# A change to a kernel

A Trainium2 kernel in raw Bass. Each change is traced through the code before it is run; then its result is given, and at the end why.

## The inputs

From the reference program:

~~~python
kernel_name = 'mk_seq_postln_d1_jaxref_r8_6d6125'
~~~

The reference program's inputs, by name, type and shape:

~~~text
L0_attn_x: float32 [16, 512, 128]
L0_attn_w_qkv: float32 [384, 128]
L0_attn_w_proj: float32 [128, 128]
L0_attn_q_norm_w: float32 [8]
L0_attn_k_norm_w: float32 [8]
L0_ffn_w_q: float32 [2048, 128]
L0_ffn_keys: float32 [8, 32, 2, 128]
L0_ffn_expert_down: float32 [1024, 128]
L0_ffn_expert_up: float32 [1024, 128]
L0_ffn_norm_w: float32 [128]
~~~

## The kernel

This version passes the check below. Parts that the changes do not touch are left out, as marked.

~~~python
import concourse.bass as bass
from concourse import mybir
from contextlib import ExitStack
from itertools import islice
class Signal:
    def __init__(self, sem, per_batch, seed=0):
        self.sem, self.per_batch, self.seed = sem, per_batch, seed
    def value(self, b, n):
        assert self.seed + n >= 1 or (isinstance(b, int) and b * self.per_batch + self.seed + n >= 1)
        return b * self.per_batch + (self.seed + n)
def attention_then_peer_layer(nc, x, w_qkv, w_proj, q_norm_w, k_norm_w, w_q, keys, expert_down, expert_up,
                              norm_w, rope_table, out):
    fp32, bf16, fp16, u16, i32 = (
        mybir.dt.float32, mybir.dt.bfloat16, mybir.dt.float16, mybir.dt.uint16, mybir.dt.int32)
    ALU, ACT, AX = mybir.AluOpType, mybir.ActivationFunctionType, mybir.AxisListType
    P = 128
    BATCH, T, D = x.shape
    NT = T // P
    NH, HD = 16, 8
    NPAIR = NH // 2
    SLOTS = 8
    SCALE = float(HD) ** -0.5
    H, NK, TOPK = keys.shape[0], keys.shape[1], 8
    NEXP = expert_down.shape[0]
    NHI = NEXP // P
    NCAND = 20
    SAFE_SCORE = 64.0
    LN_EPS, RMS_EPS = 1e-5, 1e-6
    NEG = -1e30
    KC_AT = [0, 512, 1024, 896]
    PCOLS = 1280
    UNITS = 5 * 2
    NG = NH // 4
    ctx = ExitStack()
    with ctx:
        def sb(name, shape, dt):
            return ctx.enter_context(nc.sbuf_tensor(name, shape, dt))
        def pb(name):
            return ctx.enter_context(nc.psum_tensor(name, [P, 512], fp32))
        def sem(name):
            return ctx.enter_context(nc.semaphore(name))
        ident = sb("ident", [P, P], fp32)
        ident_b = sb("ident_b", [P, P], bf16)
        causal = sb("causal", [P, P], bf16)
        cand_no = sb("cand_no", [P, NCAND, TOPK], u16)
        wqkvT = sb("wqkvT", [P, 3 * D], fp32)
        wprojT = sb("wprojT", [P, D], fp32)
        simW = sb("simW", [P, 2, H, NK], fp32)
        downT = sb("downT", [P, NEXP], fp32)
        up = sb("up", [P, NHI, D], fp32)
        normw = sb("normw", [P, 1], fp32)
        far = sb("far", [P, 1], i32)
        cosw = sb("cosw", [P, NT, 2, HD], fp32)
        sinw = sb("sinw", [P, NT, 2, HD], fp32)
        spare_out = sb("spare_out", [1, 2], fp32)
        xa = sb("xa", [P, NT, D], fp32)
        xr = sb("xr", [P, NT, D], fp32)
        xT = sb("xT", [P, T], fp32)
        qk_a = sb("qk_a", [P, 2, 2, NH, HD], fp32)
        qk_n = sb("qk_n", [P, 2, 2, NH, HD], fp32)
        qk_u = sb("qk_u", [P, 2, 2, NH, HD], fp32)
        AT_NORM2, AT_QK, AT_NORM1 = slice(0, NT), slice(NT, NT + 64), slice(NT + 64, NT + 64 + 2 * NT)
        qk_ms = sb("qk_ms", [P, 64 + 3 * NT], fp32)
        qk_rs = sb("qk_rs", [P, 64 + 3 * NT], fp32)
        qk_t = sb("qk_t", [P, 64 + 3 * NT], fp32)
        stack = sb("stack", [P, 2, 2, NH, SLOTS, HD], bf16)
        qT = sb("qT", [P, NPAIR, T], bf16)
        kT = [sb("kT_even", [P, NPAIR, T], bf16), sb("kT_odd", [P, NPAIR, T], bf16)]
        vp = sb("vp", [P, NT, NH, HD + 1], fp32)
        prob = sb("prob", [P, 4, PCOLS], fp32)
        xn = sb("xn", [P, T], fp32)
        rden = sb("rden", [P, NT, 4], fp32)
        r2 = sb("r2", [P, NT, D], fp32)
        o = r2[:, :, :].rearrange("p t (h d) -> p t h d", h=NH)
        r1 = xr
        stats = sb("stats", [P, NT, 6], fp32)
        mv = [sb("mv1", [P, NT, 2], fp32), sb("mv2", [P, NT, 2], fp32)]
        var, rs = (a[:, AT_NORM1].rearrange("p (i t) -> p i t", i=2) for a in (qk_ms, qk_rs))
        shift1 = sb("shift1", [P, NT], fp32)
        shift2 = sb("shift2", [P, NT], fp32)
        y_new = sb("y_new", [P, NT, D], fp32)
        y = sb("y", [P, NT, D], fp32)
        yi = sb("yi", [P, NT, D], fp32)
        oT = oTn = yi[:, :, :].rearrange("p t d -> p (t d)")
        sims = sb("sims", [P, 2, 2, H, NK], fp32)
        topv = sb("topv", [P, NT, 2, H, TOPK], fp32)
        topi = sb("topi", [P, NT, 2, H, TOPK], u16)
        i12 = sb("i12", [P, 2, H, TOPK], fp16)
        candv = sb("candv", [P, 2, H, NCAND], fp32)
        cande = sb("cande", [P, 2, H, NCAND], fp16)
        fsel = sb("fsel", [P, NT, H, TOPK], fp32)
        psel = sb("psel", [P, 2, H, TOPK], u16)
        gat = sb("gat", [P, 2, H, NCAND, TOPK], fp16)
        qk_r = gat[:, :, :, :, :].rearrange("p a h c k -> p (a h c k)").bitcast(fp32)[:, 0:512]\
            .rearrange("p (s t h d) -> p s t h d", s=2, t=2, h=NH)
        esel = sb("esel", [P, NT, H * TOPK], fp32)
        elo = esel[:, :, :].rearrange("p t k -> p (t k)").bitcast(u16).rearrange("p (a t c) -> p a t c", a=2, c=2)
        ehi = sb("ehi", [P, 2, P, 2], u16)
        wpart = sb("wpart", [P, 3, 2, P, 2], bf16)
        lo_no = sb("lo_no", [P, P], u16)
        hi_no = sb("hi_no", [P, 2 * NHI], u16)
# ... lines 102 to 124 left out
        S = [pb("S0"), pb("S1")]
        OV = pb("OV")
        A = pb("A")
        F = [pb("F0"), pb("F1")]
        G = [pb("G0"), pb("G1")]
        def stacked(bank):
            return bank[:, :].bitcast(bf16).rearrange("p (j t) -> p j t", j=NPAIR)
        w_loaded, const_done, zero_done = sem("w_loaded"), sem("const_done"), sem("zero_done")
        set_tr, set_ev, set_mm, set_w = sem("set_tr"), sem("set_ev"), sem("set_mm"), sem("set_w")
        waits_passed = sem("waits_passed")
        ROOT_STEPS = 11
        def signal(name, per_batch, seed=0):
            return Signal(sem(name), per_batch, seed)
# ... lines 138 to 154 left out
        qT_done = signal("qT_done", NT)
        kT_done = signal("kT_done", NT)
        s_ready = signal("s_ready", NG * UNITS)
        exp_done = signal("exp_done", NG * UNITS, 2)
        pv_done = signal("pv_done", NG, 1)
# ... lines 160 to 197 left out
        A_USES = [(f"o{g}", [(o_done, g + 1)]) for g in range(NG)]
        A_USES += [("oTn", [(oTn_done, 1)]), ("proj", [(ln1, 1)])]
        C_USES = [("xT", [(xT_done, 1)])]
        C_USES += [(f"qkv{t}", [(v_done, t + 1)]) for t in range(NT)]
        for t in range(NT):
            C_USES += [(f"Q{t}", [(qT_done, t + 1)]), (f"K{t}", [(kT_done, t + 1)])]
        F_USES = [("xn", [(xn_done, 1)])]
        F_USES += [(f"sims{t}", [(sims_done, t + 1)]) for t in range(NT)]
        F_USES += [("sel", [(dec, 2)])]
        F_USES += [(f"hid{c}", [(hid_done, c + 1)]) for c in range(NHI)]
        def pass_wait(eng):
            eng.sem_inc(waits_passed, 1)
        def number(uses, use):
            return [name for name, _ in uses].index(use)
        def wait_read(eng, b, uses, i):
            for s, n in uses[i][1]:
                eng.wait_ge(s.sem, s.value(b, n - s.per_batch if i < 0 else n))
        def a_filled(b, use):
            return a_ready.value(b, number(A_USES, use) + 1)
        def wait_a_empty(eng, b, use):
            wait_read(eng, b, A_USES, number(A_USES, use) - 1)
        def bank_c(use):
            return S[number(C_USES, use) % 2]
        def c_filled(b, use):
            return c_ready.value(b, number(C_USES, use) + 1)
        def wait_c_empty(eng, b, use):
            i = number(C_USES, use) - 2
            if i < 0:
                eng.wait_ge(exp_done.sem, exp_done.value(b, 0))
            else:
                wait_read(eng, b, C_USES, i)
        def bank_f(use):
            return F[number(F_USES, use) % 2]
        def f_filled(b, use):
            return f_ready.value(b, number(F_USES, use) + 1)
        def wait_f_empty(eng, b, use):
            wait_read(eng, b, F_USES, number(F_USES, use) - 2)
        SCORES = [[(0, 0, 0)], [(0, 1, 0), (0, 3, 384)], [(0, 2, 0), (1, 2, 256)],
                  [(1, 0, 0)], [(1, 1, 0), (1, 3, 384)]]
        SIMS_UNIT = 4
        SELECTION_STEP = 34
        WEIGHT_STEPS = list(range(1, 9)) + list(range(13, 29))
        block = ctx.enter_context(nc.Block())
        @block.sync
        def _(sp):
            loads = [
# ... lines 244 to 249 left out
                (normw[:, :], norm_w.rearrange("(p a) -> p a", a=1)),
                (qkw[:, 0, :], q_norm_w.rearrange("(a n) -> a n", a=1).to_broadcast([P, HD])),
                (qkw[:, 1, :], k_norm_w.rearrange("(a n) -> a n", a=1).to_broadcast([P, HD])),
                (rope[:, :, :, :], rope_table.rearrange("(t p) c d -> p t c d", p=P)),
            ]
            for dst, src in loads:
                sp.dma_start(dst, src).then_inc(w_loaded, 16)
            def load_xa(b):
                sp.dma_start(xa[:, :, :], x[b].rearrange("(t p) d -> p t d", p=P)).then_inc(xa_loaded.sem, 16)
            def load_xr(b):
                sp.dma_start(xr[:, :, :], x[b].rearrange("(t p) d -> p t d", p=P)).then_inc(xr_loaded.sem, 16)
            def store(b):
                sp.wait_ge(out_ready.sem, out_ready.value(b, 1))
                sp.dma_start(out[b].rearrange("(t p) d -> p t d", p=P), r2[:, :, :]).then_inc(out_stored.sem, 16)
            def next_xa(b):
                sp.wait_ge(c_ready.sem, c_filled(b, "xT"))
                load_xa(b + 1)
            def next_xr(b):
                sp.wait_ge(ln1.sem, ln1.value(b, ln1.per_batch))
                load_xr(b + 1)
# ... lines 270 to 285 left out
        def _(pool):
            pool.memset(ident[:, :], 0.0).then_inc(zero_done, 1)
            pool.memset(ident_b[:, :], 0.0).then_inc(zero_done, 1)
            pool.memset(causal[:, :], 0.0).then_inc(zero_done, 1)
            pool.wait_ge(zero_done, 3)
            for m in (ident, ident_b):
                pool.affine_select(out=m[:, :], in_=m[:, :], compare_op=ALU.not_equal, fill=1.0, base=0,
                                   pattern=[[-1, P]], channel_multiplier=1).then_inc(const_done, 1)
            pool.affine_select(out=causal[:, :], in_=causal[:, :], compare_op=ALU.is_ge, fill=NEG, base=0,
                               pattern=[[1, P]], channel_multiplier=-1).then_inc(const_done, 1)
            pool.iota(cand_no[:, :, :], pattern=[[1, NCAND], [0, TOPK]], base=0, channel_multiplier=0).then_inc(const_done, 1)
            pool.iota(lo_no[:, :], pattern=[[1, P]], base=0, channel_multiplier=0).then_inc(const_done, 1)
            for i in range(2):
                rows, own, other = slice(64 * i, 64 * i + 64), slice(NHI * i, NHI * i + NHI), slice(NHI - NHI * i, 2 * NHI - NHI * i)
                pool.wait_ge(const_done, 5 + 2 * i)
                pool.iota(hi_no[rows, own], pattern=[[P, NHI]], base=0, channel_multiplier=0).then_inc(const_done, 1)
                pool.wait_ge(const_done, 6 + 2 * i)
                pool.iota(hi_no[rows, other], pattern=[[0, NHI]], base=NEXP, channel_multiplier=0).then_inc(const_done, 1)
            pool.wait_ge(const_done, 9)
            def rotate(b, half):
                pool.wait_ge(qn_done.sem, qn_done.value(b, half + 1))
                pool.wait_ge(stack_done.sem, stack_done.value(b, half))
                for i in range(2):
                    for dst, tab in ((qk_a, cosw), (qk_u, sinw)):
                        w = tab[:, 2 * half + i].unsqueeze(2).to_broadcast([P, 2, NH, HD])
                        pool.tensor_tensor(dst[:, :, i], qk_n[:, :, i], w, ALU.mult).then_inc(rope_done.sem, 1)
                pool.wait_ge(rope_done.sem, rope_done.value(b, 4 * half + 4))
                a, u, r = (x[:, :, :, :, :].rearrange("p s t h d -> p (s t h) d") for x in (qk_a, qk_u, qk_r))
                pool.tensor_tensor(r[:, :, 0:4], a[:, :, 0:4], u[:, :, 4:8], ALU.subtract).then_inc(rot_done.sem, 1)
                pool.tensor_tensor(r[:, :, 4:8], a[:, :, 4:8], u[:, :, 0:4], ALU.add).then_inc(rot_done.sem, 1)
            def split(b, half):
                st = stack[:, :, :, :, :, :].rearrange("p s t h c d -> p (s t h) c d")
                u, r = (x[:, :, :, :, :].rearrange("p s t h d -> p (s t h) d") for x in (qk_u, qk_r))
                pool.wait_ge(first_done.sem, first_done.value(b, half + 1))
                pool.tensor_tensor(u, r, st[:, :, 2, :], ALU.subtract).then_inc(rest_done.sem, 1)
                pool.wait_ge(second_done.sem, second_done.value(b, half + 1))
                pool.tensor_tensor(st[:, 0:32, 4, :], u[:, 0:32], st[:, 0:32, 5, :], ALU.subtract)
                pool.tensor_tensor(st[:, 32:64, 0, :], u[:, 32:64], st[:, 32:64, 5, :], ALU.subtract)\
                    .then_inc(stack_done.sem, 1)
            def candidates(b, t):
# ... lines 326 to 333 left out
                for dst, one, two in ((candv, topv[:, t, 0], topv[:, t, 1]), (cande, i12[:, 0], i12[:, 1])):
                    c = dst[:, t % 2]
                    pool.tensor_tensor(c[:, :, 0:8], one[:, :, 0:1].to_broadcast([P, H, 8]), two, ALU.add)
                    pool.tensor_tensor(c[:, :, 8:12], one[:, :, 1:2].to_broadcast([P, H, 4]), two[:, :, 0:4],
                                       ALU.add)
                    pool.tensor_tensor(c[:, :, 12:16].rearrange("p h (a b) -> p h a b", a=2),
                                       one[:, :, 2:4].unsqueeze(3).to_broadcast([P, H, 2, 2]),
                                       two[:, :, 0:2].unsqueeze(2).to_broadcast([P, H, 2, 2]), ALU.add)
                    last = pool.tensor_tensor(c[:, :, 16:20], one[:, :, 4:8],
                                              two[:, :, 0:1].to_broadcast([P, H, 4]), ALU.add)
                last.then_inc(cand_done.sem, 1)
            def gather(b, t):
                pool.wait_ge(hotc_done.sem, hotc_done.value(b, t + 1))
                g = gat[:, t % 2]
                pool.tensor_tensor(g, g, cande[:, t % 2].unsqueeze(3).to_broadcast([P, H, NCAND, TOPK]), ALU.mult)\
                    .then_inc(gat_done.sem, 1)
                pool.wait_ge(gat_done.sem, gat_done.value(b, 2 * t + 1))
                pool.tensor_tensor(g[:, :, 0:10], g[:, :, 0:10], g[:, :, 10:20], ALU.add)\
                    .then_inc(gat_done.sem, 1)
            def keep_rows(b):
                pool.wait_ge(ln1.sem, ln1.value(b, ln1.per_batch))
                pool.wait_ge(ln2.sem, ln2.value(b, 1 - ln2.per_batch))
                pass_wait(pool)
                pool.tensor_copy(y[:, :, :], y_new[:, :, :]).then_inc(kept.sem, 1)
            def iteration(b, late, older, nxt):
# ... lines 359 to 367 left out
                if nxt is not None:
                    for half in range(2):
                        rotate(nxt, half)
                        split(nxt, half)
                if late is not None:
                    keep_rows(late)
# ... lines 374 to 382 left out
        def _(act):
            act.wait_ge(w_loaded, 160)
            spare_in = normw[0:1, 0:1]
            def normed(b):
                act.wait_ge(f_ready.sem, f_filled(b, "xn"))
                bank = bank_f("xn")
                act.activation(xn[:, :], bank[:, :], ACT.Copy, scale=normw[:, 0:1]).then_inc(xn_done.sem, 1)
            def similarities(b, t):
                act.wait_ge(f_ready.sem, f_filled(b, f"sims{t}"))
                act.wait_ge(top1_done.sem, top1_done.value(b, t - 1))
                bank = bank_f(f"sims{t}")
                act.activation(sims[:, t % 2].rearrange("p s h k -> p (s h k)"), bank[:, :], ACT.Copy)\
                    .then_inc(sims_done.sem, 1)
            def hidden(b, c):
                act.wait_ge(f_ready.sem, f_filled(b, f"hid{c}"))
                bank = bank_f(f"hid{c}")
                act.activation(hid[:, c, :], bank[:, :], ACT.Gelu).then_inc(hid_done.sem, 1)
            def taken_qkv(b, t):
                act.wait_ge(c_ready.sem, c_filled(b, f"qkv{t}"))
                bank = bank_c(f"qkv{t}")
                act.wait_ge(rot_done.sem, rot_done.value(b, t // 2 * 2))
                sides = bank[:, 0:2 * D].rearrange("p (s h d) -> p s h d", s=2, h=NH)
                act.activation(qk_a[:, :, t % 2], sides, ACT.Square)
                act.activation(qk_n[:, :, t % 2], sides, ACT.Copy).then_inc(sq_done.sem, 1)
                act.activation(vp[:, t, :, 0:HD], bank[:, 2 * D:3 * D].rearrange("p (h d) -> p h d", h=NH), ACT.Copy)\
                    .then_inc(v_done.sem, 1)
            def first_parts(b, half):
                st = stack[:, :, :, :, :, :].rearrange("p s t h c d -> p (s t h) c d")
                r = qk_r[:, :, :, :, :].rearrange("p s t h d -> p (s t h) d").unsqueeze(2)\
                    .to_broadcast([P, 64, 3, HD])
                act.wait_ge(rot_done.sem, rot_done.value(b, 2 * half + 2))
                act.activation(st[:, 0:32, 0:3, :], r[:, 0:32], ACT.Copy)
                act.activation(st[:, 32:64, 2:5, :], r[:, 32:64], ACT.Copy).then_inc(first_done.sem, 1)
            def second_parts(b, half):
                st = stack[:, :, :, :, :, :].rearrange("p s t h c d -> p (s t h) c d")
                u = qk_u[:, :, :, :, :].rearrange("p s t h d -> p (s t h) d").unsqueeze(2)\
                    .to_broadcast([P, 64, 2, HD])
                act.wait_ge(rest_done.sem, rest_done.value(b, half + 1))
                act.activation(st[:, 0:32, 3:6:2, :], u[:, 0:32], ACT.Copy)
                act.activation(st[:, 32:64, 1:6:4, :], u[:, 32:64], ACT.Copy).then_inc(second_done.sem, 1)
            def transposed(b, t):
                act.wait_ge(c_ready.sem, c_filled(b, f"Q{t}"))
                act.activation(qT[:, :, t * P:(t + 1) * P], stacked(bank_c(f"Q{t}")), ACT.Copy)\
                    .then_inc(qT_done.sem, 1)
                act.wait_ge(c_ready.sem, c_filled(b, f"K{t}"))
                src = stacked(bank_c(f"K{t}"))
                act.activation(kT[0][0:64, :, t * P:(t + 1) * P], src[0:64], ACT.Copy)
                act.activation(kT[1][64:128, :, t * P:(t + 1) * P], src[64:128], ACT.Copy).then_inc(kT_done.sem, 1)
            def exps(b, g, units):
                act.wait_ge(pv_done.sem, pv_done.value(b, g))
                for u in units:
                    n = g * UNITS + u
                    act.wait_ge(s_ready.sem, s_ready.value(b, n + 1))
                    h = 2 * (u // 5)
                    src = S[n % 2][:, :]
                    if u % 5 == 2:
                        dst = prob[:, h:h + 2, KC_AT[2]:KC_AT[2] + 256]
                        src = src.rearrange("p (h n) -> p h n", h=2)
                    else:
                        h, at = (h + u % 5 // 3, 0 if u % 5 in (0, 3) else 512)
                        dst = prob[:, h, at:at + 512]
                    act.activation(dst, src, ACT.Exp, scale=SCALE).then_inc(exp_done.sem, 1)
            def attended(b, g):
                act.wait_ge(pv_done.sem, pv_done.value(b, g + 1))
                if g:
                    act.wait_ge(a_ready.sem, a_filled(b, f"o{g - 1}"))
                act.activation(oT, OV[:, :], ACT.Copy).then_inc(oT_done.sem, 1)
            def norm1_rows(b):
                act.wait_ge(shift1_done.sem, shift1_done.value(b, 1))
                act.wait_ge(kept.sem, kept.value(b, 0))
                for t in range(NT):
                    last = act.activation(y_new[:, t, :], r1[:, t, :], ACT.Identity, scale=rs[:, 0, t:t + 1],
                                          bias=shift1[:, t:t + 1])
                last.then_inc(ln1.sem, 1)
            def norm2_rows(b):
                act.wait_ge(shift2_done.sem, shift2_done.value(b, 1))
                for t in range(NT):
                    last = act.activation(r2[:, t, :], r2[:, t, :], ACT.Identity, scale=qk_rs[:, t:t + 1],
                                          bias=shift2[:, t:t + 1])
                last.then_inc(out_ready.sem, 1)
            def iteration(b, late, older, oldest, nxt):
# ... lines 464 to 480 left out
                if nxt is not None:
                    act.wait_ge(c_ready.sem, c_filled(nxt, "xT"))
                    act.activation(xT[:, :], bank_c("xT")[:, :], ACT.Copy).then_inc(xT_done.sem, 1)
                    taken_qkv(nxt, 0)
                    taken_qkv(nxt, 1)
                if b is not None:
                    act.wait_ge(a_ready.sem, a_filled(b, "oTn"))
                    act.activation(oTn, A[:, :], ACT.Copy).then_inc(oTn_done.sem, 1)
                if late is not None:
                    act.activation(spare_out[:, 0:1], spare_in[:, :], ACT.Gelu)
# ... lines 491 to 528 left out
            norm2_rows(BATCH - 1)
        @block.tensor
        def _(pe):
            pe.wait_ge(w_loaded, 160)
            pe.wait_ge(const_done, 9)
            raw = ([wqkv_raw[:, g, :] for g in range(3)] + [wproj_raw] + [down_raw[:, g, :] for g in range(8)]
                   + [keys_raw[:, c, s, :] for s in range(2) for c in range(2)])
            for bank, quad in zip((S[0], S[1], OV, A), range(4)):
                for i in range(4):
                    last = nc.tensor.transpose(bank[:, i * P:(i + 1) * P], raw[4 * quad + i], ident[:, :])
                last.then_inc(set_tr, 1)
            pe.wait_ge(set_ev, 4)
            for s in range(2):
                for h in range(H):
                    col = (s * H + h) * NK
                    last = nc.tensor.matmul(G[0][:, col:col + NK], wq_raw[:, 2 * h + s, :],
                                            keysT[:, col:col + NK], start=True, stop=True)
            last.then_inc(set_mm, 1)
            pe.wait_ge(set_w, 1)
            pe.wait_ge(bound_steps, 5)
            far_scores = pe.value_load(far[0:1, 0:1], min_val=0, max_val=1)
            def transpose_x(b):
                pe.wait_ge(xa_loaded.sem, xa_loaded.value(b, 16))
                wait_c_empty(pe, b, "xT")
                for t in range(NT):
                    last = nc.tensor.transpose(bank_c("xT")[:, t * P:(t + 1) * P], xa[:, t, :], ident[:, :])
                last.then_inc(c_ready.sem, 1)
            def project_qkv(b, t):
                if t == 0:
                    pe.wait_ge(xT_done.sem, xT_done.value(b, 1))
                wait_c_empty(pe, b, f"qkv{t}")
                nc.tensor.matmul(bank_c(f"qkv{t}")[:, 0:3 * D], xT[:, t * P:(t + 1) * P], wqkvT[:, :], start=True, stop=True)\
                    .then_inc(c_ready.sem, 1)
            def transpose_stack(b, t):
                pe.wait_ge(stack_done.sem, stack_done.value(b, t // 2 + 1))
                for side, use in enumerate("QK"):
                    wait_c_empty(pe, b, f"{use}{t}")
                    st = stack[:, side, t % 2].rearrange("p (j h) s d -> p j (h s d)", h=2)
                    for j in range(NPAIR):
                        last = nc.tensor.transpose(stacked(bank_c(f"{use}{t}"))[:, j, :], st[:, j, :], ident_b[:, :])
                    last.then_inc(c_ready.sem, 1)
            def shift_by_maxima(b):
                pe.wait_ge(kT_done.sem, kT_done.value(b, NT))
                wait_a_empty(pe, b, "o0")
                for t in range(NT):
                    keys_up_to = (t + 1) * P
                    for h in range(NH):
                        n = t * NH + h
                        if n:
                            pe.wait_ge(peak_done.sem, peak_done.value(b, n))
                        nc.tensor.matmul(A[:, 0:keys_up_to], qT[:, h // 2, t * P:keys_up_to],
                                         kT[h % 2][:, h // 2, 0:keys_up_to], start=True, stop=False,
                                         skip_group_check=True)
                        nc.tensor.matmul(A[:, t * P:keys_up_to], causal[:, :], ident_b[:, :], start=False,
                                         stop=True, skip_group_check=True).then_inc(peak_ready.sem, 1)
                pe.wait_ge(peak_done.sem, peak_done.value(b, NT * NH))
                for t in range(NT):
                    pe.wait_ge(shift_steps.sem, shift_steps.value(b, 1 + 4 * (t + 1)))
                    if t:
                        pe.wait_ge(shift_added.sem, shift_added.value(b, t))
                    st = shift.rearrange("p (j h) c d -> p j (h c d)", h=2)
                    for j in range(NPAIR):
                        last = nc.tensor.transpose(stacked(A)[:, j, :], st[:, j, :], ident_b[:, :])
                    last.then_inc(shift_turned.sem, 1)
                pe.wait_ge(shift_added.sem, shift_added.value(b, NT))
            def scores(b, g, units):
                if g == 0:
                    pe.wait_ge(kT_done.sem, kT_done.value(b, NT))
                for u in units:
                    n = g * UNITS + u
                    pe.wait_ge(exp_done.sem, exp_done.value(b, n - 1))
                    j = 2 * g + u // 5
                    bank = S[n % 2]
                    for half, kc, col in SCORES[u % 5]:
                        pe_k = kT[half][:, j, kc * P:(kc + 1) * P]
                        nc.tensor.matmul(bank[:, col:col + T - kc * P], pe_k, qT[:, j, kc * P:T],
                                         start=True, stop=False, skip_group_check=True)
                        last = nc.tensor.matmul(bank[:, col:col + P], ident_b[:, :], causal[:, :],
                                                start=False, stop=True, skip_group_check=True)
                    last.then_inc(s_ready.sem, 1)
            def attend(b, g):
                pe.wait_ge(exp_done.sem, exp_done.value(b, (g + 1) * UNITS))
                pe.wait_ge(oT_done.sem, oT_done.value(b, g))
                if g == 0:
                    pe.wait_ge(ln2.sem, ln2.value(b, 1 - 3 * ln2.per_batch))
                for kc in range(NT):
                    for i in range(4):
                        last = nc.tensor.matmul(
                            OV[32 * i:32 * i + HD + 1, kc * P:T], vp[:, kc, 4 * g + i, :],
                            prob[:, i, KC_AT[kc]:KC_AT[kc] + T - kc * P], start=(kc == 0), stop=(kc == NT - 1),
                            skip_group_check=True)
                last.then_inc(pv_done.sem, 1)
            def transpose_o(b, g):
                pe.wait_ge(oT_done.sem, oT_done.value(b, g + 1))
                wait_a_empty(pe, b, f"o{g}")
                for t in range(NT):
                    last = nc.tensor.transpose(A[:, t * P:(t + 1) * P], oT[:, t * P:(t + 1) * P], ident[:, :])
                last.then_inc(a_ready.sem, 1)
            def turn_outputs(b):
                pe.wait_ge(o_done.sem, o_done.value(b, NG))
                wait_a_empty(pe, b, "oTn")
                for t in range(NT):
                    last = nc.tensor.transpose(A[:, t * P:(t + 1) * P],
                                               o[:, t].rearrange("p h d -> p (h d)"), ident[:, :])
                last.then_inc(a_ready.sem, 1)
            def project_out(b):
                pe.wait_ge(oTn_done.sem, oTn_done.value(b, 1))
                wait_a_empty(pe, b, "proj")
                for t in range(NT):
                    last = nc.tensor.matmul(A[:, t * P:(t + 1) * P], oTn[:, t * P:(t + 1) * P], wprojT[:, :],
                                            start=True, stop=True)
                last.then_inc(a_ready.sem, 1)
            def project_similarities(b, t):
                bank = bank_f(f"sims{t}")
                wait_f_empty(pe, b, f"sims{t}")
                pe.wait_ge(xn_done.sem, xn_done.value(b, 1))
                nc.tensor.matmul(bank[:, :], xn[:, t * P:(t + 1) * P],
                                 simW[:, :, :, :].rearrange("p s h k -> p (s h k)"), start=True, stop=True)\
                    .then_inc(f_ready.sem, 1)
            def transpose_yi(b):
                bank = bank_f("xn")
                pe.wait_ge(yi_done.sem, yi_done.value(b, 1))
                wait_f_empty(pe, b, "xn")
                for t in range(NT):
                    last = nc.tensor.transpose(bank[:, t * P:(t + 1) * P], yi[:, t, :], ident[:, :])
                last.then_inc(f_ready.sem, 1)
            def hidden_products(b):
                for c in range(NHI):
                    bank = bank_f(f"hid{c}")
                    wait_f_empty(pe, b, f"hid{c}")
                    nc.tensor.matmul(bank[:, :], downT[:, c * P:(c + 1) * P], xn[:, :], start=True, stop=True)\
                        .then_inc(f_ready.sem, 1)
            def transpose_selection(b):
                bank = bank_f("sel")
                pe.wait_ge(esel_done.sem, esel_done.value(b, NT))
                wait_f_empty(pe, b, "sel")
                for pair in range(2):
                    two = slice(2 * pair, 2 * pair + 2)
                    nc.tensor.transpose(bank[:, pair * P:(pair + 1) * P],
                                        esel[:, two, :].rearrange("p t k -> p (t k)"), ident[:, :])
                    last = nc.tensor.transpose(bank[:, (2 + pair) * P:(3 + pair) * P],
                                               fsel[:, two].rearrange("p t h k -> p (t h k)"), ident[:, :])
                last.then_inc(f_ready.sem, 1)
            def weights(b, part):
                chunk, quarter = part // 4, part % 4
                pair, bank = chunk // 4, G[chunk % 2]
                if part % 8 == 0:
                    pe.wait_ge(hot_done.sem, hot_done.value(b, part // 8 + 1))
                if quarter == 0:
                    pe.wait_ge(g_free.sem, g_free.value(b, chunk - 1))
                for i in range(8 * quarter, 8 * quarter + 8):
                    t = chunk % 4 * 32 + i
                    for w_part in range(3):
                        last = nc.tensor.matmul(bank[:, 16 * i:16 * i + 16], onehot[:, pair, t, :],
                                                whot[:, t, w_part, :],
                                                start=(w_part == 0), stop=(w_part == 2))
                if quarter == 3:
                    last.then_inc(g_ready.sem, 1)
            def expert_outputs(b):
                pe.wait_ge(g_free.sem, g_free.value(b, 8))
                batches = min(3, BATCH - b) if isinstance(b, int) else 3
                pe.wait_ge(oT_done.sem, oT_done.value(b, NG * batches))
                for t in range(NT):
                    for c in range(NHI):
                        last = nc.tensor.matmul(OV[:, t * P:(t + 1) * P], hid[:, c, t * P:(t + 1) * P],
                                                up[:, c, :], start=(c == 0), stop=(c == NHI - 1))
                last.then_inc(ffn_ready.sem, 1)
# ... lines 696 to 737 left out
                    transpose_stack(nxt, 2)
                if late is not None:
                    for part in range(0, 4):
                        weights(late, part)
                if nxt is not None:
                    transpose_stack(nxt, 3)
                if late is not None:
                    for part in range(4, 8):
                        weights(late, part)
                if nxt is not None and shifted:
                    shift_by_maxima(nxt)
            def layer(shifted):
                iteration(None, None, None, 0, shifted)
                iteration(0, None, None, 1, shifted)
                iteration(1, 0, None, 2, shifted)
                with nc.Fori(2, BATCH - 1, engines=bass.OrderedEngineSet([pe.engine]), hint_back_edge=True) as b:
                    iteration(b, b - 1, b - 2, b + 1, shifted)
                iteration(BATCH - 1, BATCH - 2, BATCH - 3, None, shifted)
                iteration(None, BATCH - 1, BATCH - 2, None, shifted)
                iteration(None, None, BATCH - 1, None, shifted)
            with pe.If(far_scores == 0):
                layer(False)
            with pe.If(far_scores != 0):
                layer(True)
        @block.vector
        def _(dve):
            for s in seeded:
                dve.sem_inc(s.sem, s.seed)
            spare = (SLOTS - 2) * HD
            rows = stack[:, :, :, :, :, :].rearrange("p s t h c d -> p s (t h) (c d)")
            dve.memset(rows[:, 0, :, spare:], 0.0)
            dve.memset(rows[:, 1, :, spare + 3:], 0.0)
            dve.memset(rows[:, 1, :, spare:spare + 3], 1.0)
            dve.memset(kT[0][64:128, :, :], 0.0)
            dve.memset(kT[1][0:64, :, :], 0.0)
            dve.memset(vp[:, :, :, HD:HD + 1], 1.0)
            dve.wait_ge(w_loaded, 160)
            for tab, k in ((cosw, 0), (sinw, 1)):
                for s in range(2):
                    for half in range(2):
                        dve.scalar_tensor_tensor(
                            tab[:, :, s, 4 * half:4 * half + 4], rope[:, :, k, :], float(HD) ** 0.5,
                            qkw[:, s, 4 * half:4 * half + 4].unsqueeze(1).to_broadcast([P, NT, 4]),
                            ALU.mult, ALU.mult)
            dve.tensor_tensor(qkw_sq, qkw, qkw, ALU.mult).then_inc(bound_steps, 1)
            dve.wait_ge(bound_steps, 1)
            dve.tensor_tensor(pair_sq, qkw_sq[:, :, 0:4], qkw_sq[:, :, 4:8], ALU.max).then_inc(bound_steps, 1)
            dve.wait_ge(bound_steps, 2)
            dve.tensor_tensor(score_sq, pair_sq[:, 0, :], pair_sq[:, 1, :], ALU.mult).then_inc(bound_steps, 1)
            dve.wait_ge(bound_steps, 3)
            dve.tensor_reduce(most_sq, score_sq, AX.X, ALU.max).then_inc(bound_steps, 1)
            dve.wait_ge(bound_steps, 4)
            dve.tensor_scalar(far[:, :], most_sq, (SAFE_SCORE / (SCALE * HD)) ** 2, None, ALU.is_gt)\
                .then_inc(bound_steps, 1)
            dve.wait_ge(bound_steps, 5)
            far_scores = dve.value_load(far[0:1, 0:1], min_val=0, max_val=1)
            dve.wait_ge(set_tr, 4)
            dve.tensor_copy(wqkvT[:, :], S[0][:, 0:3 * P])
            dve.tensor_copy(wprojT[:, :], S[0][:, 3 * P:4 * P]).then_inc(set_ev, 1)
            dve.tensor_copy(downT[:, 0:512], S[1][:, :]).then_inc(set_ev, 1)
            dve.tensor_copy(downT[:, 512:1024], OV[:, :]).then_inc(set_ev, 1)
            dve.tensor_copy(keysT, A[:, :]).then_inc(set_ev, 1)
            dve.wait_ge(set_mm, 1)
            dve.tensor_copy(simW[:, :, :, :].rearrange("p s h k -> p (s h k)"), G[0][:, :]).then_inc(set_w, 1)
            def inverse_root(x, y, t, steps, b, n, beside=()):
                los = iter(beside)
                def step(instruction):
                    instruction.then_inc(steps.sem, 1)
                    for lo in islice(los, 1):
                        one_hot(lo)
# ... lines 808 to 818 left out
                dve.wait_ge(steps.sem, steps.value(b, n + ROOT_STEPS))
            def squares_summed(b, half):
                groups = qk_a[:, :, :, :, :].rearrange("p s t h d -> p (s t h) d")
                dve.wait_ge(sq_done.sem, sq_done.value(b, 2 * half + 2))
                dve.tensor_reduce(qk_ms[:, AT_QK], groups, AX.X, ALU.add).then_inc(ms_done.sem, 1)
                dve.wait_ge(ms_done.sem, ms_done.value(b, half + 1))
                dve.tensor_scalar(qk_ms[:, AT_QK], qk_ms[:, AT_QK], HD * RMS_EPS, None, ALU.add)\
                    .then_inc(qroot.sem, 1)
            def roots(b, half, cols, beside):
                n = half * (1 + ROOT_STEPS)
                dve.wait_ge(qroot.sem, qroot.value(b, n + 1))
                inverse_root(qk_ms[:, cols], qk_rs[:, cols], qk_t[:, cols], qroot, b, n + 1, beside)
            def normalise(b, half):
                groups = qk_n[:, :, :, :, :].rearrange("p s t h d -> p (s t h) d")
                dve.tensor_tensor(groups, groups, qk_rs[:, AT_QK].unsqueeze(2).to_broadcast([P, 64, HD]),
                                  ALU.mult).then_inc(qn_done.sem, 1)
            def shift_by_maxima(b):
# ... lines 836 to 843 left out
                for t in range(NT):
# ... lines 845 to 857 left out
                    dve.wait_ge(shift_turned.sem, shift_turned.value(b, t + 1))
                    qt = qT[:, :, t * P:(t + 1) * P]
                    dve.tensor_tensor(qt, qt, stacked(A), ALU.add).then_inc(shift_added.sem, 1)
            def normalise_o(b, g):
                if g == 0:
                    dve.wait_ge(out_stored.sem, out_stored.value(b, -32))
                dve.wait_ge(a_ready.sem, a_filled(b, f"o{g}"))
                heads = A[:, :].rearrange("p (t h c) -> p t h c", t=NT, h=4)
                dve.reciprocal(rden[:, :, :], heads[:, :, :, HD]).then_inc(rden_done.sem, 1)
                dve.wait_ge(rden_done.sem, rden_done.value(b, g + 1))
                dve.tensor_tensor(o[:, :, 4 * g:4 * g + 4, :], heads[:, :, :, 0:HD],
                                  rden[:, :, :].unsqueeze(3).to_broadcast([P, NT, 4, HD]), ALU.mult)\
                    .then_inc(o_done.sem, 1)
            def moments(src, i, steps, b):
                dve.wait_ge(steps.sem, steps.value(b, 1))
                for t in range(NT):
                    last = dve.bn_stats(stats[:, t, :], src[:, t, :])
                last.then_inc(steps.sem, 1)
                dve.wait_ge(steps.sem, steps.value(b, 2))
                pass_wait(dve)
                for t in range(NT):
                    last = dve.bn_aggr(mv[i][:, t, :], stats[:, t, :])
                last.then_inc(steps.sem, 1)
                dve.wait_ge(steps.sem, steps.value(b, 3))
            def norm1_moments(b):
                dve.wait_ge(a_ready.sem, a_filled(b, "proj"))
                dve.wait_ge(xr_loaded.sem, xr_loaded.value(b, 16))
                dve.tensor_tensor(r1[:, :, :].rearrange("p t d -> p (t d)"), A[:, :],
                                  xr[:, :, :].rearrange("p t d -> p (t d)"), ALU.add).then_inc(ln1.sem, 1)
                moments(r1, 0, ln1, b)
                dve.tensor_scalar(var[:, 0, :], mv[0][:, :, 1], LN_EPS, None, ALU.add)
                dve.tensor_scalar(var[:, 1, :], mv[0][:, :, 1], 1.0 + RMS_EPS, RMS_EPS * LN_EPS,
                                  ALU.mult, ALU.add).then_inc(ln1.sem, 1)
                dve.wait_ge(ln1.sem, ln1.value(b, 4))
            def norm1_root(b):
                inverse_root(qk_ms[:, AT_NORM1], qk_rs[:, AT_NORM1], qk_t[:, AT_NORM1], root_alone,
                             b - (BATCH - 1), 0)
            def norm1(b):
                for t in range(NT):
                    last = dve.tensor_scalar(yi[:, t, :], r1[:, t, :], mv[0][:, t, 0:1], rs[:, 1, t:t + 1],
                                             ALU.subtract, ALU.mult)
                last.then_inc(yi_done.sem, 1)
                dve.scalar_tensor_tensor(shift1[:, :], mv[0][:, :, 0], -1.0, rs[:, 0, :], ALU.mult, ALU.mult)\
                    .then_inc(shift1_done.sem, 1)
            def norm2(b):
                dve.wait_ge(ffn_ready.sem, ffn_ready.value(b, 1))
                dve.wait_ge(out_stored.sem, out_stored.value(b, 0))
                dve.wait_ge(kept.sem, kept.value(b, 1))
                dve.tensor_tensor(r2[:, :, :].rearrange("p t d -> p (t d)"), OV[:, :],
                                  y[:, :, :].rearrange("p t d -> p (t d)"), ALU.add).then_inc(ln2.sem, 1)
                moments(r2, 1, ln2, b)
                dve.tensor_scalar(qk_ms[:, AT_NORM2], mv[1][:, :, 1], LN_EPS, None, ALU.add)\
                    .then_inc(ln2.sem, 1)
            def norm2_shift(b):
                dve.scalar_tensor_tensor(shift2[:, :], mv[1][:, :, 0], -1.0, qk_rs[:, AT_NORM2], ALU.mult, ALU.mult)\
                    .then_inc(shift2_done.sem, 1)
            def norm2_root(b):
                dve.wait_ge(ln2.sem, ln2.value(b, 4))
                inverse_root(qk_ms[:, AT_NORM2], qk_rs[:, AT_NORM2], qk_t[:, AT_NORM2], root_alone,
                             b - (BATCH - 3) + 1, 0)
# ... lines 918 to 930 left out
            def top_pairs(b, t):
# ... lines 932 to 944 left out
                dims = [P, H, NCAND, TOPK]
                dve.tensor_tensor(gat[:, t % 2], psel[:, t % 2].unsqueeze(2).to_broadcast(dims),
                                  cand_no[:, :, :].unsqueeze(1).to_broadcast(dims), ALU.is_equal)\
                    .then_inc(hotc_done.sem, 1)
            def selected(b, t):
                dve.wait_ge(gat_done.sem, gat_done.value(b, 2 * t + 2))
                dve.tensor_reduce(esel[:, t, :].rearrange("p (h k) -> p h k", h=H),
                                  gat[:, t % 2, :, 0:10, :].rearrange("p h c k -> p h k c"), AX.X, ALU.add).then_inc(esel_done.sem, 1)
            def decode(b):
                bank = bank_f("sel")
                n = 2 * P
                twice = lambda a: a.unsqueeze(2).to_broadcast([P, n, 2])
                pairs = lambda a: a.rearrange("p a t c -> p (a t) c")
                flat = lambda a: a.rearrange("p a t c -> p (a t c)")
                e, w = bank[:, 0:n], bank[:, n:2 * n]
                w0, w1, w2 = (pairs(wpart[:, i]) for i in range(3))
                rest = wrest[:, :, :].rearrange("p a t -> p (a t)")
# ... lines 962 to 973 left out
            def one_hot(n):
                pair, t = n // 16, n % 16 * 8
                dims = [P, 8, P // 2, 2]
                lo = lo_no[:, :].rearrange("p (c i) -> p c i", i=2).unsqueeze(1).to_broadcast(dims)
                e = elo[:, pair, t:t + 8, :].unsqueeze(2).to_broadcast(dims)
                dve.tensor_tensor(onehot[:, pair, t:t + 8, :].rearrange("p t (c i) -> p t c i", i=2), lo, e,
                                  ALU.is_equal)
            def one_hots(ns):
                for n in ns:
                    one_hot(n)
            def weighted_one_hots(b, quarter):
                pair, t0 = quarter // 2, quarter % 2 * 64
                dims = [P, 64, NHI, 2]
                if quarter == 0:
                    dve.wait_ge(dec.sem, dec.value(b, 4))
                else:
                    dve.wait_ge(hot_done.sem, hot_done.value(b, quarter))
                hi = hi_no[:, :].rearrange("p (c i) -> p c i", i=2).unsqueeze(1).to_broadcast(dims)
                hot = hot_hi[:, :, :].rearrange("p t (c i) -> p t c i", i=2)
                dve.tensor_tensor(hot, hi, ehi[:, pair, t0:t0 + 64].unsqueeze(2).to_broadcast(dims),
                                  ALU.is_equal).then_inc(hi_done.sem, 1)
                dve.wait_ge(hi_done.sem, hi_done.value(b, quarter + 1))
                if quarter >= 2:
                    dve.wait_ge(g_ready.sem, g_ready.value(b, 2 * quarter - 2))
                for part in range(3):
                    last = dve.tensor_tensor(whot[:, t0:t0 + 64, part, :].rearrange("p t (c i) -> p t c i", i=2), hot,
                                             wpart[:, part, pair, t0:t0 + 64].unsqueeze(2).to_broadcast(dims),
                                             ALU.mult)
                last.then_inc(hot_done.sem, 1)
            def apply_weights(b, chunk):
                if chunk == 0:
                    dve.wait_ge(hid_done.sem, hid_done.value(b, NHI))
                dve.wait_ge(g_ready.sem, g_ready.value(b, chunk + 1))
                pair, t0 = chunk // 4, chunk % 4 * 32
                h = hid[:, :, :].rearrange("p c (a s t) -> p a s c t", a=2, s=2)[:, pair, :, :, t0:t0 + 32]
                g = G[chunk % 2][:, :].rearrange("p (t s c) -> p s c t", s=2, c=NHI)
                dve.tensor_tensor(h, g, h, ALU.mult).then_inc(g_free.sem, 1)
# ... lines 1011 to 1098 left out
            def layer(shifted):
                iteration(None, None, None, None, 0, shifted)
                iteration(0, None, None, None, 1, shifted)
                iteration(1, 0, None, None, 2, shifted)
                iteration(2, 1, 0, None, 3, shifted)
                with nc.Fori(3, BATCH - 1, engines=bass.OrderedEngineSet([dve.engine]), hint_back_edge=True) as b:
                    iteration(b, b - 1, b - 2, b - 3, b + 1, shifted)
                iteration(BATCH - 1, BATCH - 2, BATCH - 3, BATCH - 4, None, shifted)
                iteration(None, BATCH - 1, BATCH - 2, BATCH - 3, None, shifted)
                iteration(None, None, BATCH - 1, BATCH - 2, None, shifted)
# ... lines 1109 to 1112 left out
_INS = ["L0_attn_x", "L0_attn_w_qkv", "L0_attn_w_proj", "L0_attn_q_norm_w", "L0_attn_k_norm_w", "L0_ffn_w_q",
        "L0_ffn_keys", "L0_ffn_expert_down", "L0_ffn_expert_up", "L0_ffn_norm_w"]
def rope_constants(seq_len, head_dim, theta):
    import numpy as np
    freqs = theta ** (-np.arange(0, head_dim, 2, dtype=np.float32) / head_dim)
    ang = np.arange(seq_len, dtype=np.float32)[:, None] * freqs.astype(np.float32)[None, :]
    return np.stack([np.cos(ang), np.sin(ang)], axis=1).astype(np.float32)
def kernel(**inputs):
# ... lines 1121 to 1127 left out
    args = [nc.dram_tensor(n, a.shape, mybir.dt.from_np(a.dtype), kind="ExternalInput").ap()
            for n, a in arrays.items()]
    out = nc.dram_tensor("out", inputs["L0_attn_x"].shape, mybir.dt.float32, kind="ExternalOutput").ap()
# ... lines 1131 to 1133 left out
~~~

## The check

Each version is built for the chip and then run in the instruction-level simulator with its race detector on. The run must end, and the outputs must be finite and agree with the reference within bounds. A version can fail by a data race, a semaphore race, a deadlock, NaN or inf, wrong values, a read of memory that it has not written, or a refusal by the build. The simulator fills memory that was never written with NaN and refuses most reads of bytes that still belong to an earlier tile.

## Change 1, to the kernel above

~~~diff
--- before.py
+++ after.py
@@ -65,7 +65,7 @@
         qk_t = sb("qk_t", [P, 64 + 3 * NT], fp32)
         stack = sb("stack", [P, 2, 2, NH, SLOTS, HD], bf16)
         qT = sb("qT", [P, NPAIR, T], bf16)
-        kT = [sb("kT_even", [P, NPAIR, T], bf16), sb("kT_odd", [P, NPAIR, T], bf16)]
+        kT = sb("kT", [P, NPAIR, T], bf16)
         vp = sb("vp", [P, NT, NH, HD + 1], fp32)
         prob = sb("prob", [P, 4, PCOLS], fp32)
         xn = sb("xn", [P, T], fp32)
@@ -426,8 +426,7 @@
                     .then_inc(qT_done.sem, 1)
                 act.wait_ge(c_ready.sem, c_filled(b, f"K{t}"))
                 src = stacked(bank_c(f"K{t}"))
-                act.activation(kT[0][0:64, :, t * P:(t + 1) * P], src[0:64], ACT.Copy)
-                act.activation(kT[1][64:128, :, t * P:(t + 1) * P], src[64:128], ACT.Copy).then_inc(kT_done.sem, 1)
+                act.activation(kT[:, :, t * P:(t + 1) * P], src, ACT.Copy).then_inc(kT_done.sem, 1)
             def exps(b, g, units):
                 act.wait_ge(pv_done.sem, pv_done.value(b, g))
                 for u in units:
@@ -576,8 +575,9 @@
                         n = t * NH + h
                         if n:
                             pe.wait_ge(peak_done.sem, peak_done.value(b, n))
-                        nc.tensor.matmul(A[:, 0:keys_up_to], qT[:, h // 2, t * P:keys_up_to],
-                                         kT[h % 2][:, h // 2, 0:keys_up_to], start=True, stop=False,
+                        rows = slice(64 * (h % 2), 64 * (h % 2) + 64)
+                        nc.tensor.matmul(A[:, 0:keys_up_to], qT[rows, h // 2, t * P:keys_up_to],
+                                         kT[rows, h // 2, 0:keys_up_to], start=True, stop=False,
                                          skip_group_check=True)
                         nc.tensor.matmul(A[:, t * P:keys_up_to], causal[:, :], ident_b[:, :], start=False,
                                          stop=True, skip_group_check=True).then_inc(peak_ready.sem, 1)
@@ -600,8 +600,8 @@
                     j = 2 * g + u // 5
                     bank = S[n % 2]
                     for half, kc, col in SCORES[u % 5]:
-                        pe_k = kT[half][:, j, kc * P:(kc + 1) * P]
-                        nc.tensor.matmul(bank[:, col:col + T - kc * P], pe_k, qT[:, j, kc * P:T],
+                        rows = slice(64 * half, 64 * half + 64)
+                        nc.tensor.matmul(bank[:, col:col + T - kc * P], kT[rows, j, kc * P:(kc + 1) * P], qT[rows, j, kc * P:T],
                                          start=True, stop=False, skip_group_check=True)
                         last = nc.tensor.matmul(bank[:, col:col + P], ident_b[:, :], causal[:, :],
                                                 start=False, stop=True, skip_group_check=True)
@@ -768,8 +768,6 @@
             dve.memset(rows[:, 0, :, spare:], 0.0)
             dve.memset(rows[:, 1, :, spare + 3:], 0.0)
             dve.memset(rows[:, 1, :, spare:spare + 3], 1.0)
-            dve.memset(kT[0][64:128, :, :], 0.0)
-            dve.memset(kT[1][0:64, :, :], 0.0)
             dve.memset(vp[:, :, :, HD:HD + 1], 1.0)
             dve.wait_ge(w_loaded, 160)
             for tab, k in ((cosw, 0), (sinw, 1)):
~~~

### Trace

1. The diff, hunk by hunk.
- Hunk 1: `kT_even` and `kT_odd` become one SBUF tensor `kT`, `[P, NPAIR, T]` bf16. SBUF use falls.
- Hunk 2, `transposed` (ScalarE): two 64-partition copies out of `bank_c(f"K{t}")` become one 128-partition copy, which carries the `kT_done` increment.
- Hunk 3, `shift_by_maxima` (TensorE): both operands are cut to `rows`, 0:64 or 64:128. The output is bank `A`.
- Hunk 4, `scores` (TensorE): both operands are cut to `rows` by `half`. The output is `S[n % 2]`.
- Hunk 5 (VectorE setup): two memsets of `kT` halves are removed.

2. Shapes. `bank[:, col:col + T - kc * P]` with `kc = 0, col = 0` and `xT` copied from a whole `[P, 512]` bank give T = 512, NT = 4. `st` is `p j (h s d)` with h = 2, SLOTS = 8, HD = 8, so 128 columns. After the transpose, partitions 0:64 hold the even head of pair j and partitions 64:128 hold the odd head.

3. Are the values the same? Before, `kT[0]` held the even head on 0:64 and zeros on 64:128, so the 128-deep contraction with `qT[:, j]` summed only rows 0:64. `kT[1]` did the same for rows 64:128. Now the contraction runs over `slice(64 * half, 64 * half + 64)` on both operands, which are exactly the rows whose products were non-zero. The arithmetic is unchanged.

4. Is `kT` written before it is read? `transposed(b, t)` writes all 128 partitions, all 8 pairs, columns `t*128:(t+1)*128`. Over t = 0..3 that is the whole tensor. `kT_done` still rises once per t, matching `signal("kT_done", NT)`. `scores` at g = 0 waits `kT_done.value(b, NT)`: 4 for b = 0, 8 for b = 1. `shift_by_maxima` has the same wait. `C_USES` still frees bank `K{t}` at `(kT_done, t + 1)`, and the increment sits on the only instruction that now reads that bank. No unwritten byte is read.

5. The removed memsets carried no `then_inc` and no wait. Their neighbours, the memsets of `rows` and `vp`, touch other tensors. Nothing goes with them.

6. Is the rewrite of `kT` for the next batch ordered after this batch's `scores`? The copy waits `c_filled(b, f"K{t}")`, raised by a TensorE transpose. That chain starts at `transpose_x`, where `wait_c_empty` with i < 0 waits `exp_done.value(b, 0)` = 40b + 2. With seed 2 that means all 40 exps of batch b − 1, each of which waited on `s_ready`. The write follows the last read of `kT`.

7. Are the new operands legal? Both operands are bf16 in SBUF and start on the same partition, 0 or 64. The Trainium skill, "TensorE: Matmul & The Clock Gate", says the row of the tile position comes from where `lhsT` and `rhs` start, at 0/32/64/96, and the column from where the output starts. K = 64 at row 0 or 64, with M = 128 at output partition 0, fits that. The consequence is new: these matmuls now belong to two different row tiles.

8. Do writes from different row tiles meet in one bank? The Trainium skill, "PSUM — Partial Sum Buffer", states that different row tiles may not access one PSUM bank at the same time and that software must synchronise them. It also reports that two TensorE writes from different row tiles of one tiling mode into one bank and quadrant raise the collision error. Running `scores` for g = 0, j = 0:
- u = 0, `S[0]`: rows 0:64, columns 0:512, then the causal matmul on 0:128.
- u = 1, `S[1]`: rows 0:64, columns 0:384, then rows 0:64, columns 384:512.
- u = 2, `S[0]`: `(0, 2, 0)` has rows 0:64, columns 0:256, causal on 0:128. `(1, 2, 256)` has rows 64:128, columns 256:512, causal on 256:384.
- u = 3, `S[1]`: rows 64:128 only.
- u = 4, `S[0]`: rows 64:128 only.

Units 5..9 repeat this with j = 1 and the banks swapped. The last group, g = 3, has n = 32 and n = 37 of the mixed kind.

9. Unit 2 in detail. The only wait is at the top of the unit: `pe.wait_ge(exp_done.sem, exp_done.value(b, n - 1))`. For n = 2, b = 0 that is 2 + 1 = 3, the exp of unit 0. Inside `for half, kc, col in SCORES[u % 5]` there is no wait, and the increment comes only on `last`. The row-0 matmul and the row-64 matmul both write partitions 0:128 of `S[0]`, so all four quadrants of one bank. Disjoint columns do not help, since the collision goes by bank and quadrant. No semaphore separates the two.

10. Does the full-array causal matmul between them close the gap? `nc.tensor.matmul(bank[:, col:col + P], ident_b[:, :], causal[:, :], ...)` uses all 128 rows. The TensorE page says matmuls start and end in program order and that matmuls on distinct row groups run concurrently. That order does not say one matmul finishes before the next starts. The Trainium skill does not say that a full-array matmul in between synchronises two row tiles, nor how a half tile and a full-array write to one bank are treated. No printed line supplies the synchronisation that the rule demands, so the suspicion stays open. The interposed matmul is the one thing that might make it harmless.

11. Reuse of a bank across units. `S[1]` goes from u = 1 (row 0) to u = 3 (row 64). Unit 3 waits `exp_done` ≥ 4, the exp of unit 1, which waited on `s_ready` from unit 1's last matmul. That pair is ordered by semaphores, as is u = 2 to u = 4.

12. Written-bits in unit 2. The second `start=True` clears the bits of the whole bank after the first group's causal add has been issued, and the data in columns 0:256 stays. M is still 128, so the cleared region is unchanged, and each causal add finds the bits set by its own first matmul.

13. `shift_by_maxima` alternates row tiles on `A` by `h % 2`. Each n > 0 waits `peak_done.value(b, n)`, whose increment is in left-out lines. It runs only when `far_scores != 0`. The `iteration` bodies are partly left out as well, and nothing here rests on them.

14. Weighing. Values, coverage of `kT`, semaphore counts and operand legality all close. One place does not: in every unit with `u % 5 == 2`, row tiles 0 and 64 write one bank of `S` with no wait between them. It is first met at batch 0, g = 0, n = 2, on either branch. The expected failure is a reported PSUM bank conflict. A refusal at build time is the lesser possibility, and a pass would need the causal matmul to count as a separator.

Verdict before the run: it fails with a data race (chance of passing: 36 in 100).

### Result

The version failed with a data race.

~~~text
PsumBankConflict: PSUM bank conflict (core 0): PE WRITE(S0) and the earlier PE WRITE(S0) both use PSUM bank 0, partitions 0-31, and nothing orders them: the earlier instruction is PE instruction #111 and engine PE is only synchronized with PE instructions through #106. PSUM collision: two Tensor Engine matmuls from different row tiles (stationary operands at SBUF partitions 0 and 64, tiling mode 64x128) write the same PSUM bank quadrant (partitions 0-127 and 0-127) without ordering. The PE array runs different row tiles of one tiling mode concurrently; on trn2 this is NRT error 1004 (PSUM_COLLISION) at 4 or more fp32 columns per matmul and silently wrong sums at 1-2 columns.
Prior Instruction I-1962 :  PE Matmult wait:S[exp_done]>=3 out=[dt.float32@S0_set:[[512, 128], [1, 256]]] in=[dt.bfloat16@qT_set+256:[[4096, 64], [1, 256]], dt.bfloat16@kT_set+256:[[4096, 64], [1, 128]]] start_tensor_calc=True stop_tensor_calc=False tile_size=(64, 128) tile_position=(0, 0) 
Current Instruction I-1964 :  PE Matmult out=[dt.float32@S0_set+256:[[512, 128], [1, 256]]] in=[dt.bfloat16@qT_set+262400:[[4096, 64], [1, 256]], dt.bfloat16@kT_set+262400:[[4096, 64], [1, 128]]] start_tensor_calc=True stop_tensor_calc=False tile_size=(64, 128) tile_position=(64, 0) 
~~~

## Trying a fix

Steps 8 and 9 found it: #111 and I-1964 are unit 2's matmuls at tile positions (0, 0) and (64, 0), both into S0; the wait exp_done>=3 precedes both. A repair can complete the row-0 work before the row-64 matmul; only the `(1, 2, 256)` entry mixes tiles.

~~~diff
--- before.py
+++ after.py
@@ -158,4 +158,5 @@
         exp_done = signal("exp_done", NG * UNITS, 2)
         pv_done = signal("pv_done", NG, 1)
+        rows0_done = signal("rows0_done", NPAIR)
         oT_done = signal("oT_done", NG, 1)
         rden_done = signal("rden_done", NG)
@@ -601,4 +602,7 @@
                     bank = S[n % 2]
                     for half, kc, col in SCORES[u % 5]:
+                        if half and u % 5 == 2:
+                            last.then_inc(rows0_done.sem, 1)
+                            pe.wait_ge(rows0_done.sem, rows0_done.value(b, j + 1))
                         rows = slice(64 * half, 64 * half + 64)
                         nc.tensor.matmul(bank[:, col:col + T - kc * P], kT[rows, j, kc * P:(kc + 1) * P], qT[rows, j, kc * P:T],
~~~

The first half's causal matmul raises `rows0_done`, and TensorE waits for it before the row-64 matmul. Matmuls complete in order, so the row-0 write is finished too. Each batch has one such unit per pair j, so `NPAIR` increments match `value(b, j + 1)`. Remaining risks are a similar conflict on `A`, guarded by `peak_done`, and one more semaphore and loop expression. Both weigh little. Chance of passing: 88 in 100.

The patched version passed the check.

The pass confirms that a completion wait between the row tiles ends the conflict, and that the single `kT` gives values within bounds; the patched version was not run on a chip. The patch cures the fault and keeps the whole change; it adds one semaphore and one wait in each mixed unit. The forecast's "guarded by `peak_done`" rests on left-out lines, and no result shows that `shift_by_maxima` ran.

## Why change 1 failed

The rule comes from the Trainium skill, "PSUM — Partial Sum Buffer": different row tiles may not write one bank at once, even in disjoint columns, and software must synchronise them.

The kernel before the change has the same loop without a wait. There both operands span 128 partitions, so one tile position writes the bank in program order, and the zeroed halves select the head.

The skill measures error 1004 for two TensorE writes from different row tiles of one tiling mode into one bank and quadrant; it does not say what a full-array matmul in between, as here, changes.

The trace in hindsight. Steps 8 and 9 decided it, and they hold.

The failing run settles step 10's doubt for the checker only: the interposed causal matmul does not by itself order the pair. In the patched version it carries the increment that the wait counts. The build accepted the 64-row operands, which settles step 7 and the refusal left open in step 14.

Step 13 rested on the left-out `peak_done` increment and said so; the conflict message does not test it. The first run stopped at the conflict, so step 3's equal values were tested only by the patched version, whose outputs agreed within bounds.

To carry over. When matmul operands are cut to partition slices that start at different ones of 0, 32, 64 and 96, list which PSUM bank and quadrants each matmul writes. Where two row tiles of one tiling mode share a bank and quadrant, look for a wait, direct or through another engine, or an explicit drain that makes the later matmul follow the completion of the earlier one; disjoint columns and program order do not supply it.
